# A change to a kernel

A Trainium2 kernel in raw Bass. Each change is traced through the code before it is run; then its result is given, and at the end why.

## The inputs

The reference program's inputs, by name, type and shape:

~~~text
L0_attn_x: float32 [8, 512, 128]
L0_attn_ln_g: float32 [128]
L0_attn_ln_b: float32 [128]
L0_attn_w_xproj: float32 [128, 192]
L0_attn_w_dt: float32 [64, 128]
L0_attn_b_dt: float32 [128]
L0_attn_A_log: float32 [128, 64]
L0_attn_D_ssm: float32 [128]
L0_attn_w_ssm_out: float32 [128, 128]
L0_attn_wq: float32 [128, 128]
L0_attn_wk: float32 [128, 32]
L0_attn_wv: float32 [128, 32]
L0_attn_wo: float32 [128, 128]
L0_attn_rel_bias: float32 [65, 16]
L0_attn_w_wm: float32 [128, 128]
L0_attn_b_wm: float32 [128]
L0_attn_episodic: float32 [1, 512, 16]
L0_attn_w_dc1: float32 [16, 64]
L0_attn_b_dc1: float32 [64]
L0_attn_w_dc2: float32 [64, 128]
L0_attn_b_dc2: float32 [128]
L0_attn_w_imp: float32 [128, 1]
L0_attn_b_imp: float32 [1]
L0_attn_w_conv: float32 [128, 4]
L0_attn_b_conv: float32 [128]
L0_ffn_kernel: float32 [128, 128]
L0_ffn_bias: float32 [128]
L0_ffn_a: float32 [128, 16]
L0_ffn_b: float32 [16, 128]
~~~

## The kernel

This version passes the check below. Parts that the changes do not touch are left out, as marked.

~~~python
from contextlib import ExitStack
import concourse.bass as bass
from concourse import mybir
F32 = mybir.dt.float32
BF16 = mybir.dt.bfloat16
ALU = mybir.AluOpType
ACT = mybir.ActivationFunctionType
AX = mybir.AxisListType
NB = 8
L = 512
D = 128
NT = L // 128
H, KVH, HD = 16, 4, 8
REP = H // KVH
W = 32
NBLK = L // W
# ... lines 17 to 19 left out
DTR = 64
SE = 512
CD = 16
TAPS = 4
RANK = 16
EPS = 1e-5
MASKED = -1.0e9
BIG = 3.0e38
UNITS = D // 2
# ... lines 29 to 31 left out
RELPAD = 160
# ... lines 33 to 44 left out
AT = {"project": 0, "reduce": 3, "y_start": 6, "y_copy": 5, "proj_copy": 10, "residual": 13, "aggr2": 14,
      "root2": 13, "normalise2": 16, "output": 20,
# ... lines 47 to 52 stand in the diff
BIAS_LAG, EXP_LAG, INV_LAG, NORM_LAG, PT_LAG, PT_COPY_LAG, PV_LAG, AO_COPY_LAG = 1, (2, 3), 4, 4, 9, 9, 11, 11
# ... lines 54 to 72 left out
N_Q_DMA = KVH * REP
N_V_DMA = 12
def hybrid_block_kernel(nc, x, ln_g, ln_b, w_xproj, w_dt, b_dt, A_log, D_ssm, w_ssm_out, wq, wk, wv,
# ... lines 76 to 78 left out
    with ctx:
        def sb(name, shape, dt=F32):
            return ctx.enter_context(nc.sbuf_tensor(name, shape, dt))
        def sem(name):
            return ctx.enter_context(nc.semaphore(name))
        bank = [ctx.enter_context(nc.psum_tensor(f"bank{i}", [128, 512], F32)) for i in range(8)]
        dtP, uP, yP, sP, ptP, jobP = bank[0:2], bank[2:4], bank[4], bank[5], bank[6], bank[7]
        ident = sb("ident", [128, 128])
# ... lines 87 to 93 left out
        w_dt_s = sb("w_dt_s", [DTR, D])
# ... lines 95 to 99 left out
        wo_p = sb("wo_p", [128, REP, D])
        w_ssm = sb("w_ssm", [D, D])
        w_x = sb("w_x", [D, D])
        cs_id = sb("cs_id", [D, D])
        convdiag = sb("convdiag", [D, TAPS, D])
        ddiag = sb("ddiag", [D, D])
        cols = sb("cols", [128, 8])
        g_col, b_col, bdt_col, bconv_col, bwm_col, bdc2_col, dssm_col = (cols[:, i:i + 1] for i in range(7))
        bwm_s = sb("bwm_s", [128, 1])
        bdc1_col = sb("bdc1_col", [DTR, 1])
        wconv_s = sb("wconv_s", [128, TAPS])
        alog2 = sb("alog2", [D, 2, NS])
        A_rep = sb("A_rep", [128, UNITS])
        epi = sb("epi", [128, 4, CD])
        w_dc1_s = sb("w_dc1_s", [CD, 64])
        w_dc2_s = sb("w_dc2_s", [64, D])
# ... lines 116 to 119 left out
        bias3 = sb("bias3", [128, 3, KVH, 3 * W])
        wf = sb("wf", [D, D])
# ... lines 122 to 127 left out
        fa = sb("fa", [D, RANK])
        faT = sb("faT", [RANK, D])
        fb = sb("fb", [RANK, D])
        bias_row = sb("bias_row", [1, D])
# ... lines 132 to 142 left out
        B2 = [sb(f"B2_{p}", [128, L]) for p in range(2)]
# ... lines 144 to 146 left out
        sp_t = sb("sp_t", [D, L])
        uv = sb("uv", [D, L])
        dti, dtv, res = sp_l[0:DTR, :], sp_t, (sp_e, sp_r)
        parts = [sb(f"parts{i}", [D, 3, L], BF16) for i in range(2)]
        spread = [[sb(f"spread{i}_{p}", [96, 4, L], BF16) for p in range(2)] for i in range(2)]
        qn = sb("qn", [H * HD, L])
        v_tok = sb("v_tok", [128, NT, KVH * 32])
        q4 = sb("q4", [128, NBLK, REP, W])
# ... lines 155 to 161 stand in the diff
        s_sb = sb("s_sb", [128, 2, KVH, 3 * W])
        nmax = sb("nmax", [128, 2, KVH])
        prob = sb("prob", [128, 4, KVH, 3 * W])
        psum_r = sb("psum_r", [128, 4, KVH])
        pinv = sb("pinv", [128, 4, KVH])
        probT = sb("probT", [3 * W, KVH, 128])
        ao4 = sb("ao4", [128, REP, L])
# ... lines 169 to 174 left out
        cv_v = sb("cv_v", [D, L])
        cv_a = sb("cv_a", [D, L])
        cs = sb("cs", [D, L])
        fT = sb("fT", [D, L])
        x1 = sb("x1", [128, NT, D])
        outb = sb("outb", [128, NT, D])
        st2 = sb("st2", [128, NT, 6])
# ... lines 182 to 189 stand in the diff
        rel_out = sem("rel_out")
        bias_in = sem("bias_in")
        bias_done = sem("bias_done")
        pool_zeros = sem("pool_zeros")
        w_padded = sem("w_padded")
        w_scaled = sem("w_scaled")
        const_ready = sem("const_ready")
        init = sem("init")
        dt_ready, u_ready = sem("dt_ready"), sem("u_ready")
        exp_done, dbx_done, scan_done = sem("exp_done"), sem("dbx_done"), sem("scan_done")
        prod_done, red_done, y_started, y_evac = sem("prod_done"), sem("red_done"), sem("y_started"), sem("y_evac")
        s_ready, s_max = sem("s_ready"), sem("s_max")
        p_exp, p_inv, p_norm = sem("p_exp"), sem("p_inv"), sem("p_norm")
        pt_ready, pt_evac, pv_ready, ao_evac = sem("pt_ready"), sem("pt_evac"), sem("pv_ready"), sem("ao_evac")
# ... lines 204 to 210 stand in the diff
        INDEX = {"p": PRE, "m": MEM, "t": TAIL}
        def wait(eng, s, value):
            if isinstance(value, int) and value <= 0:
                return
            eng.wait_ge(s, value)
        def job_count(fam, B, name):
            return B * COUNT[fam] + INDEX[fam][name] + 1
        def column(v):
            return v.rearrange("(p a) -> p a", a=1)
        def job_bank(front, name):
            return bank[4 + PRE[name] % 4] if front else jobP
        def wait_job(eng, fam, B, name):
            wait(eng, ready[fam], job_count(fam, B, name))
        def run_batches(eng, front, body, tail):
# ... lines 225 to 229 left out
            body(NB - 1, 1)
            tail(NB - 1, 1)
        def first(B):
            return isinstance(B, int) and B == 0
        def last(B):
            return isinstance(B, int) and B == NB - 1
        INIT = {n: i + 1 for i, n in enumerate(
            ["A_t", "A_e", "A_n", "rel_t", "rel_c",
# ... lines 238 to 244 stand in the diff
                     "u": (uv, dtv, xnT, ALU.mult)}
            o, a, b, op = steps[name]
            wait(eng, sp_step, B * N_SP + SP[name] - 1)
            eng.tensor_tensor(o[:, :], a[:, :], b[:, :], op).then_inc(sp_step, 1)
        def part_step(eng, B, name):
            i = int(name[-1])
            v = (dtv, uv)[i]
            if name[0] == "r":
                wait(eng, sp_step, B * N_SP + SP["hi1"] + i)
                eng.tensor_tensor(res[i][:, :], v[:, :], parts[i][:, 0, :], ALU.subtract).then_inc(sp_step, 1)
            else:
                wait(eng, sp_step, B * N_SP + SP["mid1"] + i)
                eng.tensor_tensor(parts[i][:, 2, :], res[i][:, :], parts[i][:, 1, :], ALU.subtract) \
# ... lines 258 to 260 left out
        def _(sp):
            def x_load(b):
                sp.dma_start(x_sb[:, b, :, :], x[b].rearrange("(t p) d -> p t d", p=128)) \
                    .then_inc(x_in[min(b, 1)], 16)
# ... lines 265 to 271 stand in the diff
                             (wv_raw[:, :, :].rearrange("d a b -> d (a b)"), wv)):
                sp.dma_start(dst, src).then_inc(w_first, 16)
                n += 1
                if n == 2:
                    for j in range(2):
# ... lines 277 to 282 stand in the diff
            flat = rel_dram.rearrange("h q k -> (h q k)")
            for v in range(3):
                for r in range(REP):
                    src = bass.AP(flat.tensor, flat.offset + r * W * RELPAD + W,
# ... lines 287 to 299 stand in the diff
                for part, made in enumerate(("hi", "mid", "lo")):
                    for i in range(2):
                        wait(sp, sp_step, B * N_SP + SP[f"{made}{i}"])
# ... lines 303 to 314 stand in the diff
                        blocks = [n for n in range(NBLK) if 0 <= n - 1 + j < NBLK and (n - 1 + j) % 4 == m]
                        t0 = (blocks[0] - 1 + j) // 4
                        sp.dma_start(vw[32 * j:32 * j + 32, blocks[0]:blocks[-1] + 1:4, :, :]
                                     .rearrange("p n g h -> p n (g h)"),
                                     v_tok[32 * m:32 * m + 32, t0:t0 + len(blocks), :]).then_inc(v_in, 16)
            def store(B, p):
                wait(sp, out_ready, B + 1)
                dst = out[B] if isinstance(B, int) else out[bass.ds(B, 1)].rearrange("a l d -> (a l) d")
                sp.dma_start(dst.rearrange("(t p) d -> p t d", p=128), outb[:, :, :]).then_inc(out_done, 16)
            run_batches(sp, front, body, store)
            sp.wait_ge(out_done, 16 * NB)
        @block.scalar
        def _(act):
# ... lines 328 to 336 left out
            act.wait_ge(const_ready, 1)
            nc.scalar.activation(relpad[:, W:W + 2 * W + 1], jobP[0:H, 0:2 * W + 1], ACT.Copy,
                                 scale=-1.0).then_inc(init, 1)
            def setup_step(s):
                if s == 0:
# ... lines 342 to 364 stand in the diff
                wait(act, ln_step, B * N_LN + LN["xa"])
# ... lines 366 to 368 left out
            def pre_job(name, B, p, front=False):
# ... lines 370 to 379 left out
                elif name == "dtpre":
                    nc.scalar.activation(sp_e[:, :], job[:, :], ACT.Abs, bias=bdt_col).then_inc(sp_step, 1)
                    nc.scalar.activation(sp_r[:, :], job[:, :], ACT.Relu, bias=bdt_col).then_inc(sp_step, 1)
                    act.wait_ge(sp_step, B * N_SP + SP["relu"])
                    act.sem_inc(done["p"], 1)
                    return
                elif name == "k":
                    for g in range(KVH):
                        ins = nc.scalar.activation(k4[32 * g:32 * g + 32, g, HALO:HALO + L],
                                                   job[32 * g:32 * g + 32, :], ACT.Copy)
                elif name == "v":
# ... lines 391 to 397 stand in the diff
                nc.scalar.activation(sp_e[:, :], sp_e[:, :], ACT.Exp, scale=-1.0).then_inc(sp_step, 1)
# ... lines 399 to 401 left out
            def high_parts(B):
                wait(act, parts_in, B * 16 * N_PARTS_DMA)
# ... lines 404 to 422 left out
            def unit_exp(B, s):
                i, q = divmod(s, 4)
                wait(act, dt_ready, B * UNITS + s + 1)
                wait(act, scan_done, B * UNITS + s - 3)
# ... lines 427 to 447 left out
            def ao_copy(B, k):
# ... lines 449 to 451 left out
                nc.scalar.activation(ao4[:, :, k * W:(k + 1) * W],
                                     ptP[:, 0:128].rearrange("p (r q) -> p r q", r=REP), ACT.Copy).then_inc(ao_evac, 1)
            def mem_exp(B, t):
# ... lines 455 to 461 left out
                act.sem_inc(done["m"], 1)
            def memT_copy(B, t):
# ... lines 464 to 466 left out
                nc.scalar.activation(mprobT[:, :, t * 128:(t + 1) * 128],
                                     jobP[:, :].rearrange("p (c t) -> p c t", c=4), ACT.Copy).then_inc(done["m"], 1)
            def conv_bias(B):
                wait_job(act, "m", B, "conv")
                nc.scalar.activation(cv_v[:, :], jobP[:, :], ACT.Identity, bias=bconv_col).then_inc(cv_step, 1)
                act.wait_ge(cv_step, B * N_CV + CV["v"])
                act.sem_inc(done["m"], 1)
            def conv_tanh(B):
                nc.scalar.activation(cv_a[:, :], cv_v[:, :], ACT.Tanh, scale=0.5).then_inc(cv_step, 1)
            def proj_copy(B):
                wait_job(act, "t", B, "proj")
                nc.scalar.activation(fT[:, :], jobP[:, :], ACT.Identity, bias=bwm_s[:, :]).then_inc(done["t"], 1)
            def zT_copy(B):
                wait_job(act, "t", B, "zT")
                nc.scalar.activation(zT[:, :], jobP[:, :], ACT.Copy).then_inc(done["t"], 1)
# ... lines 482 to 492 left out
            def body(B, p):
                for s in range(UNITS):
                    if s + AHEAD < UNITS:
                        unit_exp(B, s + AHEAD)
# ... lines 497 to 503 stand in the diff
                        if s == AT["proj_copy"]:
# ... lines 505 to 537 left out
        def _(pe):
# ... lines 539 to 543 left out
            pe.wait_ge(const_ready, 1)
            pe.wait_ge(a_in, 16 * 3)
            nc.tensor.transpose(jobP[:, 0:D], alog2[:, :, :].rearrange("p j n -> p (j n)"), ident[:, :]).then_inc(init, 1)
            pe.wait_ge(init, INIT["A_n"])
            nc.tensor.transpose(jobP[0:H, 0:2 * W + 1], rel_raw[:, :], ident[0:2 * W + 1, 0:2 * W + 1]).then_inc(init, 1)
            pe.wait_ge(init, INIT["rel_c"])
            pe.wait_ge(w_first, 16 * N_FIRST_DMA)
            def setup_step(s):
                if s == 0:
# ... lines 553 to 580 stand in the diff
            def fill(fam, B, name):
                if before[0] is not None:
                    f, b, n = before[0]
                    wait(pe, done[f], job_count(f, b, n))
# ... lines 585 to 587 left out
            def pre_job(name, B, p, front=False):
# ... lines 589 to 591 left out
                elif PRE[name] >= 4:
                    pe.wait_ge(done["p"], PRE[name] - 3)
# ... lines 594 to 599 left out
                elif name == "dti":
                    wait(pe, done["p"], job_count("p", B, "xnT"))
                    ins = mm(job[0:DTR, :], w_dti[:, :], xnT[:, :], start=True, stop=True)
                elif name == "dtpre":
                    wait(pe, done["p"], job_count("p", B, "dti"))
# ... lines 605 to 618 left out
            def unit_u(B, p, s):
                i, q = divmod(s, 4)
                wait(pe, dbx_done, B * UNITS + s - 1)
                mm(uP[s % 2][:, :], sel_bc[:, i, :, :].rearrange("k j n -> k (j n)"), spread[1][p][:, q, :],
                   start=True, stop=True).then_inc(u_ready, 1)
            def unit_dt(B, p, s):
                i, q = divmod(s, 4)
                if s == 0:
                    wait(pe, parts_in, (B + 1) * 16 * N_PARTS_DMA)
                wait(pe, exp_done, B * UNITS + s - 1)
                mm(dtP[s % 2][:, :], sel_bc[:, i, :, :].rearrange("k j n -> k (j n)"), spread[0][p][:, q, :],
                   start=True, stop=True).then_inc(dt_ready, 1)
            def front(B, p):
                for name in PRE:
                    if name == "q":
                        pe.wait_ge(const_ready, 3)
# ... lines 635 to 640 left out
            def y_start(B, p):
                if first(B):
                    pe.wait_ge(w_scaled, 1)
                wait(pe, y_evac, B)
                mm(yP[:, :], ddiag[:, :], xaT[p][:, HALO:HALO + L], start=True, stop=False,
                   skip_group_check=True).then_inc(y_started, 1)
            def reduce_group(B, i):
                wait(pe, prod_done, B * UNITS + 4 * i + 4)
# ... lines 649 to 651 left out
                ins.then_inc(red_done, 1)
# ... lines 653 to 659 stand in the diff
            def prob_transposes(B, k):
                wait(pe, p_norm, B * NBLK + k + 1)
                wait(pe, ao_evac, B * NBLK + k)
                for g in range(KVH):
                    ins = nc.tensor.transpose(ptP[0:3 * W, g * 128:(g + 1) * 128], prob[:, k % 4, g, :], ident[:, :])
                ins.then_inc(pt_ready, 1)
            def values(B, p, k):
                if k == 0:
                    wait(pe, v_in, (B + 1) * 16 * N_V_DMA)
# ... lines 669 to 690 left out
            def project(B, p, n):
# ... lines 692 to 697 left out
                elif n < 6:
                    wait(pe, done["m"], job_count("m", B, "pt3"))
# ... lines 700 to 707 left out
            def tail_job(name, B, p):
                fill("t", B, name)
                if name == "back":
                    wait(pe, done["t"], job_count("t", B, "proj"))
# ... lines 712 to 715 left out
                else:
                    wait(pe, done["t"], job_count("t", B, "zT"))
# ... lines 718 to 722 left out
            def body(B, p):
                before[0] = ("p", B, "v")
                for s in range(UNITS):
                    if s < UNITS - 1:
# ... lines 727 to 729 left out
                    if s + AHEAD < UNITS:
                        unit_dt(B, p, s + AHEAD)
# ... lines 732 to 738 stand in the diff
                        if 0 <= s - AT["project"] < N_PROJ:
# ... lines 740 to 774 left out
        def _(dve):
            v = nc.vector
            def pad_weights():
                dve.wait_ge(const_ready, 2)
# ... lines 779 to 808 stand in the diff
                    v.tensor_scalar(wsc[:, 1:2], wsc[:, 3:4], 7.0, None, ALU.mult)
                    v.tensor_scalar(wsc[:, 2:3], wsc[:, 0:1], 1.0 / 7.0, None, ALU.mult).then_inc(init, 1)
                    dve.wait_ge(init, INIT["w_s"])
                    v.tensor_scalar(wf_abs[:, :], wf[:, :], wsc[:, 1:2], ROUND, ALU.mult, ALU.add).then_inc(init, 1)
                    dve.wait_ge(init, INIT["w_q1"])
# ... lines 814 to 820 stand in the diff
                dve.wait_ge(x_in[0], 16)
                if not first(B):
                    dve.wait_ge(x_in[1], 16 * (NB - 1))
# ... lines 824 to 848 left out
            def front(B, p):
# ... lines 850 to 855 left out
                for name in ("log1p", "dt", "u"):
# ... lines 857 to 873 stand in the diff
                wait(dve, p_exp, B * NBLK + k - 1)
            def bias_and_max(B, k):
                row = 0 if k == 0 else 2 if k == NBLK - 1 else 1
                for g in range(KVH):
                    ins = v.tensor_tensor_reduce(s_sb[:, k % 2, g, :], sP[:, g * 3 * W:(g + 1) * 3 * W],
                                                 bias3[:, row, g, :], 1.0, BIG, ALU.add, ALU.min,
# ... lines 880 to 894 left out
            def conv_gate(B):
                wait(dve, cv_step, B * N_CV + CV["tanh"])
                wait(dve, ready["t"], B * N_TAIL - N_TAIL + 1)
                v.scalar_tensor_tensor(cs[:, :], cv_a[:, :], 1.0, cv_v[:, :], ALU.add, ALU.mult).then_inc(cv_step, 1)
            def residual(B):
# ... lines 900 to 903 left out
                dve.sem_inc(done["t"], 1)
# ... lines 905 to 909 left out
            def aggr2(B):
# ... lines 911 to 913 left out
                dve.wait_ge(l2_step, B * N_L2 + L2["aggr"])
# ... lines 915 to 927 stand in the diff
                dve.sem_inc(done["t"], 1)
            def body(B, p):
                for s in range(UNITS):
# ... lines 931 to 935 left out
                    if s == AT["aggr2"] and not first(B):
                        stats2_there(B - 1)
                    unit_input(B, p, s)
# ... lines 939 to 945 stand in the diff
                    k = block_at(s, INV_LAG)
# ... lines 947 to 983 left out
        def _(pool):
# ... lines 985 to 988 left out
            g.memset(ident[:, :], 0.0).then_inc(pool_zeros, 1)
            pool.wait_ge(pool_zeros, 1)
            g.affine_select(out=ident[:, :], in_=ident[:, :], compare_op=ALU.not_equal, fill=1.0, base=0,
                            pattern=[[-1, 128]], channel_multiplier=1).then_inc(const_ready, 1)
            def other_constants():
                g.memset(wo_p[:, :, :], 0.0)
                g.memset(wv_p[:, :, :], 0.0)
                g.memset(wk_p[:, :, :], 0.0).then_inc(const_ready, 1)
# ... lines 997 to 1014 left out
                for j in range(2):
# ... lines 1016 to 1018 left out
                    if j == 0:
                        ins.then_inc(pool_zeros, 1)
# ... lines 1021 to 1044 stand in the diff
                               (rr2, vr[:, :], mhalf, ALU.pow))[n]
                wait(pool, ln_step, B * N_LN + LN["ve"] + n)
                g.tensor_tensor(o[:, :], a, b[:, :], op).then_inc(ln_step, 1)
            def front(B, p):
# ... lines 1049 to 1055 stand in the diff
                    wait(pool, red_done, B * GROUPS + s // 4 - 1)
                g.tensor_tensor(prod[:, s % 8, :], hst[:, s % 4, :], C2[p][:, :], ALU.mult).then_inc(prod_done, 1)
            def prob_norm(B, k):
                wait(pool, p_inv, B * NBLK + k + 1)
                g.tensor_tensor(prob[:, k % 4, :, :], prob[:, k % 4, :, :],
                                pinv[:, k % 4, :].unsqueeze(2).to_broadcast([128, KVH, 3 * W]), ALU.mult) \
# ... lines 1062 to 1107 left out
~~~

## The check

Each version is built for the chip and then run in the instruction-level simulator with its race detector on. The run must end, and the outputs must be finite and agree with the reference within bounds. A version can fail by a data race, a semaphore race, a deadlock, NaN or inf, wrong values, a read of memory that it has not written, or a refusal by the build. The simulator fills memory that was never written with NaN and refuses most reads of bytes that still belong to an earlier tile.

## Change 1, to the kernel above

~~~diff
--- before.py
+++ after.py
@@ -47,6 +47,7 @@
       "ln_stats": 3, "ln_aggr": 4, "ln_root": 4, "ln_apply": 11, "scale_xn": 13,
       "softplus_logs": 25, "rounding": 26, "log1p": 26, "dt": 28, "u": 29, "high": 34,
       "r0": 33, "r1": 34, "mid": 39, "lo0": 39, "lo1": 40, "tanh": 37, "gate": 40}
+SETUP_AT = 5
 M_MAX_LAG, M_EXP_LAG, M_NORM_LAG = 1, 2, 3
 SC_FIRST, SC_STEP = 0, 34
 SCORES_AT = {(SC_FIRST + SC_STEP * k) // 10: k for k in range(NBLK)}
@@ -155,7 +156,7 @@
         k4 = sb("k4", [128, KVH, LP])
         vw = sb("vw", [3 * W, NBLK, KVH, 32])
         dA = sb("dA", [128, 4, L])
-        dbx = sb("dbx", [128, 2, L])
+        dbx = sb("dbx", [128, 3, L])
         hst = sb("hst", [128, 4, L])
         prod = sb("prod", [128, 8, L])
         yT = sb("yT", [D, L])
@@ -182,8 +183,7 @@
         mv2 = sb("mv2", [128, NT, 2])
         vz = sb("vz", [128, NT])
         rz = sb("rz", [128, NT])
-        z = sb("z", [128, NT, D])
-        zT = fT
+        zT, z = fT, outb
         x_in = [sem(f"x_in{i}") for i in range(2)]
         w_first, w_in = sem("w_first"), sem("w_in")
         a_in = sem("a_in")
@@ -204,7 +204,8 @@
         ready = {f: sem(f"{f}_job_ready") for f in "pmt"}
         done = {f: sem(f"{f}_job_done") for f in "pmt"}
         ln_step, sp_step, cv_step, l2_step = sem("ln_step"), sem("sp_step"), sem("cv_step"), sem("l2_step")
-        parts_in, q_in, v_in = sem("parts_in"), sem("q_in"), sem("v_in")
+        parts_in, v_in = sem("parts_in"), sem("v_in")
+        q0_in, q_in = sem("q0_in"), sem("q_in")
         m_max, m_exp, m_inv, m_norm = sem("m_max"), sem("m_exp"), sem("m_inv"), sem("m_norm")
         out_ready, out_done = sem("out_ready"), sem("out_done")
         COUNT = {"p": N_PRE, "m": N_MEM, "t": N_TAIL}
@@ -238,7 +239,20 @@
              "epi_t", "epi_c", "hid", "gelu", "dec", "dec_c", "dec_s", "dec_t", "dec_m",
              "w_abs", "w_max", "w_maxt", "w_max1", "w_bc", "w_c", "w_r", "w_s", "w_q1", "w_q2", "w_q3",
              "fa_t", "fa_c", "ab", "W2"])}
-        N_FIRST_DMA, N_W_DMA = 12, 19
+        N_FIRST_DMA, N_W_DMA = 13, 18
+        def spread_heads(eng, B):
+            wait(eng, done["p"], job_count("p", B, "q"))
+            for g in range(KVH):
+                for r in range(REP):
+                    h = g * REP + r
+                    eng.dma_start(q4[32 * g:32 * g + HD, :, r, :],
+                                  qn[h * HD:(h + 1) * HD, :].rearrange("p (n q) -> p n q", q=W)) \
+                        .then_inc(q0_in if first(B) else q_in, 16)
+        def wait_heads(eng, B):
+            if first(B):
+                eng.wait_ge(q0_in, 16 * N_Q_DMA)
+            else:
+                wait(eng, q_in, B * 16 * N_Q_DMA)
         def softplus_step(eng, B, name):
             steps = {"log1p": (sp_l, sp_l, sp_t, ALU.subtract),
                      "dt": (dtv, sp_l, sp_r, ALU.add),
@@ -265,7 +279,7 @@
             x_load(0)
             n = 0
             for dst, src in ((g_col, column(ln_g)), (b_col, column(ln_b)), (w_dti[:, :], w_xproj[:, 0:DTR]),
-                             (w_dt_s[:, :], w_dt), (bdt_col, column(b_dt)),
+                             (w_dt_s[:, :], w_dt), (bdt_col, column(b_dt)), (dssm_col, column(D_ssm)),
                              (w_B2[:, 0, :], w_xproj[:, DTR:DTR + NS]), (w_B2[:, 1, :], w_xproj[:, DTR:DTR + NS]),
                              (w_C2[:, 0, :], w_xproj[:, DTR + NS:]), (w_C2[:, 1, :], w_xproj[:, DTR + NS:]),
                              (wq_s[:, :], wq), (wk_raw[:, :, :].rearrange("d a b -> d (a b)"), wk),
@@ -277,6 +291,8 @@
                         sp.dma_start(alog2[:, j, :], A_log).then_inc(a_in, 16)
             assert n == N_FIRST_DMA
             sp.dma_start(rel_raw[:, :], rel_bias).then_inc(a_in, 16)
+            for b in range(1, NB):
+                x_load(b)
             sp.wait_ge(init, INIT["rel_c"])
             sp.dma_start(rel_dram, relpad[:, :].unsqueeze(1).to_broadcast([H, W, RELPAD])).then_inc(rel_out, 16)
             sp.wait_ge(rel_out, 16)
@@ -287,13 +303,28 @@
                                   [[RELPAD - 1, W], [REP * W * RELPAD, KVH], [1, 3 * W]])
                     sp.dma_start(bias3[r * W:(r + 1) * W, v, :, :], src).then_inc(bias_in, 16)
             def body(B, p):
-                if first(B):
-                    for b in range(1, NB):
-                        x_load(b)
                 if not first(B):
                     store(B - 1, 1 - p)
                 if not last(B):
                     front(B + 1, 1 - p)
+            def load_weights():
+                n = 0
+                for dst, src in ((bconv_col, column(b_conv)), (bwm_col, column(b_wm)), (bdc2_col, column(b_dc2)),
+                                 (wconv_s[:, :], w_conv),
+                                 (epi[:, :, :], episodic[0].rearrange("(c p) k -> p c k", p=128)),
+                                 (w_dc1_s[:, :], w_dc1), (bdc1_col[:, :], column(b_dc1)), (w_dc2_s[:, :], w_dc2),
+                                 (wf[:, :], ffn_w), (fa[:, :], ffn_a), (fb[:, :], ffn_b),
+                                 (bias_row[:, :], ffn_bias.rearrange("(a n) -> a n", a=1)),
+                                 (w_ssm[:, :], w_ssm_out), (w_x[:, :], w_wm)):
+                    sp.dma_start(dst, src).then_inc(w_in, 16)
+                    n += 1
+                sp.wait_ge(const_ready, 2)
+                for g in range(KVH):
+                    sp.dma_start(wo_p[32 * g:32 * g + HD, :, :],
+                                 wo[g * REP * HD:(g + 1) * REP * HD, :].rearrange("(r h) e -> h r e", r=REP)) \
+                        .then_inc(w_in, 16)
+                    n += 1
+                assert n == N_W_DMA
             def front(B, p):
                 wait(sp, u_ready, (B - 1) * UNITS)
                 wait(sp, dt_ready, (B - 1) * UNITS)
@@ -303,12 +334,10 @@
                         for c in range(4):
                             sp.dma_start(spread[i][p][32 * part:32 * part + 32, c, :],
                                          parts[i][32 * c:32 * c + 32, part, :]).then_inc(parts_in, 16)
-                wait(sp, done["p"], job_count("p", B, "q"))
-                for g in range(KVH):
-                    for r in range(REP):
-                        h = g * REP + r
-                        sp.dma_start(q4[32 * g:32 * g + HD, :, r, :],
-                                     qn[h * HD:(h + 1) * HD, :].rearrange("p (n q) -> p n q", q=W)).then_inc(q_in, 16)
+                if not first(B):
+                    spread_heads(sp, B)
+                if first(B):
+                    load_weights()
                 wait(sp, done["p"], job_count("p", B, "v"))
                 for j in range(3):
                     for m in range(4):
@@ -342,23 +371,23 @@
                     act.wait_ge(w_in, 16 * N_W_DMA)
                     act.wait_ge(init, INIT["epi_t"])
                     nc.scalar.activation(epiT, jobP[0:CD, :], ACT.Copy).then_inc(init, 1)
-                if s == 2:
+                if s == 1:
                     act.wait_ge(init, INIT["hid"])
                     nc.scalar.activation(hidT, jobP[0:64, :], ACT.Gelu, bias=bdc1_col[:, :]).then_inc(init, 1)
-                if s == 4:
+                if s == 2:
                     act.wait_ge(init, INIT["dec"])
                     nc.scalar.activation(decT, jobP[:, :], ACT.Identity, bias=bdc2_col).then_inc(init, 1)
                     act.wait_ge(init, INIT["dec_c"])
                     nc.scalar.activation(decTs[:, :], decT, ACT.Copy, scale=float(D) ** -0.5).then_inc(init, 1)
-                if s == 6:
+                if s == 3:
                     act.wait_ge(init, INIT["dec_t"])
                     nc.scalar.activation(dec_m[:, :, :].rearrange("p c d -> p (c d)"), jobP[:, :], ACT.Copy,
                                          scale=RW_MEM * MEM_MIX).then_inc(init, 1)
                     nc.scalar.activation(wf_abs[:, :], wf[:, :], ACT.Abs).then_inc(init, 1)
-                if s == 10:
+                if s == 5:
                     act.wait_ge(init, INIT["w_bc"])
                     nc.scalar.activation(wsc[:, 0:1], jobP[:, 0:1], ACT.Copy).then_inc(init, 1)
-                if s == 12:
+                if s == 6:
                     act.wait_ge(init, INIT["fa_t"])
                     nc.scalar.activation(faT[:, :], jobP[0:RANK, 0:D], ACT.Copy).then_inc(init, 1)
             def scale_xn(B):
@@ -391,7 +420,8 @@
                     wait(act, v_in, B * 16 * N_V_DMA)
                     ins = nc.scalar.activation(v_tok[:, :, :].rearrange("p t h -> p (t h)"), job[:, :], ACT.Copy)
                 else:
-                    wait(act, q_in, B * 16 * N_Q_DMA)
+                    if not first(B):
+                        wait_heads(act, B - 1)
                     ins = nc.scalar.activation(qn[:, :], job[:, :], ACT.Copy, scale=-float(HD) ** -0.5)
                 ins.then_inc(done["p"], 1)
             def softplus_logs(B):
@@ -497,7 +527,7 @@
                     elif not last(B):
                         unit_exp(B + 1, s + AHEAD - UNITS)
                     if first(B):
-                        setup_step(s)
+                        setup_step(s - SETUP_AT)
                     else:
                         if s == AT["y_copy"]:
                             y_copy(B - 1)
@@ -553,28 +583,28 @@
                     pe.wait_ge(w_in, 16 * N_W_DMA)
                     wait(pe, done["p"], job_count("p", 0, "v"))
                     transposes([epi[:, c, :] for c in range(4)], CD, 128).then_inc(init, 1)
-                if s == 2:
+                if s == 1:
                     pe.wait_ge(init, INIT["epi_c"])
                     mm(jobP[0:64, :], w_dc1_s[:, :], epiT, start=True, stop=True).then_inc(init, 1)
-                if s == 4:
+                if s == 2:
                     pe.wait_ge(init, INIT["gelu"])
                     mm(jobP[:, :], w_dc2_s[:, :], hidT, start=True, stop=True).then_inc(init, 1)
-                if s == 6:
+                if s == 3:
                     pe.wait_ge(init, INIT["dec_s"])
                     transposes([decT[:, c * 128:(c + 1) * 128] for c in range(4)], 128, 128).then_inc(init, 1)
-                if s == 8:
+                if s == 4:
                     pe.wait_ge(init, INIT["w_max"])
                     nc.tensor.transpose(jobP[0:1, 0:D], wmax[:, :], ident[:, :]).then_inc(init, 1)
-                if s == 10:
+                if s == 5:
                     pe.wait_ge(init, INIT["w_max1"])
                     mm(jobP[:, 0:1], ones_row[:, :], wmax1[:, :], start=True, stop=True).then_inc(init, 1)
-                if s == 12:
+                if s == 6:
                     pe.wait_ge(init, INIT["w_q3"])
                     nc.tensor.transpose(jobP[0:RANK, 0:D], fa[:, :], ident[:, :]).then_inc(init, 1)
-                if s == 13:
+                if s == 7:
                     pe.wait_ge(init, INIT["fa_c"])
                     mm(jobP[:, 0:D], faT[:, :], fb[:, :], start=True, stop=True).then_inc(init, 1)
-                if s == 14:
+                if s == 8:
                     pe.wait_ge(init, INIT["W2"])
                     pe.wait_ge(w_scaled, 2)
             before = [None]
@@ -653,7 +683,7 @@
             def scores(B, p, k):
                 if k == 0:
                     wait(pe, done["p"], job_count("p", B, "k"))
-                    wait(pe, q_in, (B + 1) * 16 * N_Q_DMA)
+                    wait_heads(pe, B)
                 wait(pe, s_max, B * NBLK + k)
                 mm(sP[:, 0:KVH * 3 * W], q4[:, k, :, :].rearrange("p r q -> p (r q)"), k4[:, :, k * W:k * W + 3 * W],
                    start=True, stop=True).then_inc(s_ready, 1)
@@ -732,7 +762,7 @@
                     elif not last(B):
                         unit_dt(B + 1, 1 - p, s + AHEAD - UNITS)
                     if first(B):
-                        setup_step(s)
+                        setup_step(s - SETUP_AT)
                     else:
                         if s == AT["reduce"]:
                             reduce_group(B - 1, GROUPS - 1)
@@ -779,30 +809,30 @@
                 dve.wait_ge(w_first, 16 * N_FIRST_DMA)
                 v.tensor_copy(wv_p[:, :, 0:HD], wv_raw[:, :, :])
                 v.tensor_copy(wk_p[:, :, 0:HD], wk_raw[:, :, :]).then_inc(w_padded, 1)
+                v.tensor_scalar(ddiag[:, :], ident[:, :], dssm_col, None, ALU.mult).then_inc(w_scaled, 1)
+            def finish_bias():
+                dve.wait_ge(bias_in, 16 * 3 * REP)
+                v.memset(bias3[:, 0, :, 0:W], -MASKED)
+                v.memset(bias3[:, 2, :, 2 * W:3 * W], -MASKED).then_inc(bias_done, 1)
+                dve.wait_ge(bias_done, 1)
             def setup_step(s):
-                if s == 0:
-                    dve.wait_ge(bias_in, 16 * 3 * REP)
-                    v.memset(bias3[:, 0, :, 0:W], -MASKED)
-                    v.memset(bias3[:, 2, :, 2 * W:3 * W], -MASKED).then_inc(bias_done, 1)
-                    dve.wait_ge(bias_done, 1)
-                if s == 2:
+                if s == 1:
                     dve.wait_ge(w_in, 16 * N_W_DMA)
                     v.tensor_scalar(wo_p[:, :, :], wo_p[:, :, :], RW_ATTN, None, ALU.mult)
                     v.tensor_scalar(w_ssm[:, :], w_ssm[:, :], RW_SSM, None, ALU.mult)
                     v.scalar_tensor_tensor(w_x[:, :], w_x[:, :], RW_MEM, ident[:, :], ALU.mult, ALU.add)
                     v.tensor_scalar(cs_id[:, :], ident[:, :], 0.5 * RW_CONV, None, ALU.mult)
                     v.tensor_scalar(bwm_s[:, :], bwm_col, RW_MEM, None, ALU.mult)
-                    v.tensor_scalar(ddiag[:, :], ident[:, :], dssm_col, None, ALU.mult).then_inc(w_scaled, 1)
                     for k in range(TAPS):
                         ins = v.tensor_scalar(convdiag[:, k, :], ident[:, :], wconv_s[:, k:k + 1], None, ALU.mult)
                     ins.then_inc(w_scaled, 1)
-                if s == 6:
+                if s == 3:
                     dve.wait_ge(init, INIT["w_abs"])
                     v.tensor_reduce(wmax[:, :], wf_abs[:, :], AX.X, ALU.max).then_inc(init, 1)
-                if s == 8:
+                if s == 4:
                     dve.wait_ge(init, INIT["w_maxt"])
                     v.tensor_reduce(wmax1[:, :], jobP[0:1, 0:D], AX.X, ALU.max).then_inc(init, 1)
-                if s == 10:
+                if s == 5:
                     dve.wait_ge(init, INIT["w_c"])
                     v.reciprocal(wsc[:, 3:4], wsc[:, 0:1]).then_inc(init, 1)
                     dve.wait_ge(init, INIT["w_r"])
@@ -814,7 +844,7 @@
                     v.tensor_scalar(wf_abs[:, :], wf_abs[:, :], ROUND, 7.0, ALU.subtract, ALU.min).then_inc(init, 1)
                     dve.wait_ge(init, INIT["w_q2"])
                     v.tensor_scalar(wf_abs[:, :], wf_abs[:, :], -8.0, wsc[:, 2:3], ALU.max, ALU.mult).then_inc(init, 1)
-                if s == 13:
+                if s == 7:
                     dve.wait_ge(init, INIT["ab"])
                     v.tensor_tensor(W2[:, :], wf_abs[:, :], jobP[:, 0:D], ALU.add).then_inc(init, 1)
             def ln_stats(B):
@@ -857,17 +887,18 @@
                     softplus_step(v, B, name)
                 for name in ("r0", "r1", "lo0", "lo1"):
                     part_step(v, B, name)
+                finish_bias()
             def unit_input(B, p, s):
                 if s == 0:
                     wait(dve, done["p"], job_count("p", B, "C"))
                 wait(dve, u_ready, B * UNITS + s + 1)
-                wait(dve, scan_done, B * UNITS + s - 1)
-                v.tensor_tensor(dbx[:, s % 2, :], uP[s % 2][:, :], B2[p][:, :], ALU.mult).then_inc(dbx_done, 1)
+                wait(dve, scan_done, B * UNITS + (s - 2 if s else 0))
+                v.tensor_tensor(dbx[:, s % 3, :], uP[s % 2][:, :], B2[p][:, :], ALU.mult).then_inc(dbx_done, 1)
             def unit_scan(B, s):
                 wait(dve, exp_done, B * UNITS + s + 1)
                 wait(dve, dbx_done, B * UNITS + s + 1)
                 wait(dve, prod_done, B * UNITS + s - 3)
-                v.tensor_tensor_scan(hst[:, s % 4, :], dA[:, s % 4, :], dbx[:, s % 2, :], 0.0, ALU.mult,
+                v.tensor_tensor_scan(hst[:, s % 4, :], dA[:, s % 4, :], dbx[:, s % 3, :], 0.0, ALU.mult,
                                      ALU.add).then_inc(scan_done, 1)
             def scores_there(B, k):
                 wait(dve, s_ready, B * NBLK + k + 1)
@@ -915,13 +946,13 @@
                 v.tensor_scalar(vz[:, :], mv2[:, :, 1], EPS, None, ALU.add).then_inc(l2_step, 1)
             def normalise2(B):
                 wait(dve, l2_step, B * N_L2 + L2["r"])
+                wait(dve, out_done, B * 16)
                 for t in range(NT):
                     ins = v.tensor_scalar(z[:, t, :], x1[:, t, :], mv2[:, t, 0:1], rz[:, t:t + 1], ALU.subtract,
                                           ALU.mult)
                 ins.then_inc(l2_step, 1)
             def output(B):
                 wait_job(dve, "t", B, "ffn")
-                wait(dve, out_done, B * 16)
                 v.tensor_tensor(outb[:, :, :], jobP[:, :].rearrange("p (t d) -> p t d", t=NT), x1[:, :, :], ALU.add) \
                     .then_inc(out_ready, 1)
                 dve.wait_ge(out_ready, B + 1)
@@ -939,7 +970,7 @@
                     if s >= 1:
                         unit_scan(B, s - 1)
                     if first(B):
-                        setup_step(s)
+                        setup_step(s - SETUP_AT)
                     k = block_at(s, BIAS_LAG)
                     if k is not None:
                         bias_and_max(B, k)
@@ -1021,24 +1052,6 @@
                         turn += 1
                         pool.wait_ge(pool_zeros, turn)
                 ins.then_inc(const_ready, 1)
-            def load_weights():
-                n = 0
-                for dst, src in ((bconv_col, column(b_conv)), (bwm_col, column(b_wm)), (bdc2_col, column(b_dc2)),
-                                 (dssm_col, column(D_ssm)), (wconv_s[:, :], w_conv),
-                                 (epi[:, :, :], episodic[0].rearrange("(c p) k -> p c k", p=128)),
-                                 (w_dc1_s[:, :], w_dc1), (bdc1_col[:, :], column(b_dc1)), (w_dc2_s[:, :], w_dc2),
-                                 (wf[:, :], ffn_w), (fa[:, :], ffn_a), (fb[:, :], ffn_b),
-                                 (bias_row[:, :], ffn_bias.rearrange("(a n) -> a n", a=1)),
-                                 (w_ssm[:, :], w_ssm_out), (w_x[:, :], w_wm)):
-                    pool.dma_start(dst, src).then_inc(w_in, 16)
-                    n += 1
-                pool.wait_ge(const_ready, 2)
-                for g in range(KVH):
-                    pool.dma_start(wo_p[32 * g:32 * g + HD, :, :],
-                                 wo[g * REP * HD:(g + 1) * REP * HD, :].rearrange("(r h) e -> h r e", r=REP)) \
-                        .then_inc(w_in, 16)
-                    n += 1
-                assert n == N_W_DMA
             def ln_root_step(B, n):
                 o, a, b, op = ((rr, ve[:, :], mhalf, ALU.pow), (vr, mv[:, :, 1], rr, ALU.mult),
                                (vr, vr[:, :], rr, ALU.mult), (vr, vr[:, :], eps_t, ALU.add),
@@ -1049,7 +1062,7 @@
                 for n in range(5):
                     ln_root_step(B, n)
                 other_constants()
-                load_weights()
+                spread_heads(pool, B)
             def unit_product(B, p, s):
                 wait(pool, scan_done, B * UNITS + s + 1)
                 if s % 4 == 0:
~~~

### Trace

1. Hunks in order.
 - `SETUP_AT = 5` is new.
 - `dbx` grows from 2 to 3 slots.
 - `z` loses its own tile and becomes `outb`.
 - `q0_in` is a new semaphore beside `q_in`.
 - `N_FIRST_DMA, N_W_DMA` go from 12, 19 to 13, 18; `spread_heads` and `wait_heads` are added.
 - The `dssm_col` load joins the `w_first` list; the `x_load(b)` calls for b 1..7 move before the `rel_c` wait.
 - `load_weights` moves from Pool to SP, inside `front(0)`; batch 0's q spread moves from SP to Pool.
 - The `setup_step` numbers on ACT, PE and DVE become consecutive and are called with `s - SETUP_AT`.
 - `ddiag` moves into `pad_weights`; the `bias3` memsets move into `finish_bias`, at the end of DVE `front`.
 - `unit_input` and `unit_scan` use `s % 3`; the `out_done` wait moves from `output` to `normalise2`.

2. Counts. The first list now holds g, b, dti, dt_s, bdt, dssm, B2 twice, C2 twice, wq, wk and wv, which is 13; both PE and DVE wait for 16 * 13 by name. The `load_weights` list holds 14 entries plus 4 `wo_p` pieces, which is 18. Both asserts hold.

3. Space. `dbx` gains 512 * 4 = 2048 bytes per partition, and the old `z` gave back NT * D * 4 = 4 * 128 * 4 = 2048. The net is zero. One semaphore more is small against the 256 on the core, of which some are reserved.

4. `dbx` slots. Can unit s overwrite a slot whose scan is pending? Unit 3 takes slot 0, last read by scan 0, and waits `scan_done` >= 1. Unit 30 also takes slot 0 and waits 28, so scan 27 is over. Unit 63 takes slot 0 and waits 61, so scan 60 is over.
 Batch edge: unit 63 used slot 0 (63 = 3 * 21), and unit 0 of the next batch takes slot 0 again. A plain s-2 would wait B*64-2, too little; `(s - 2 if s else 0)` waits for B*64, all scans. Units 1 and 2 take slots last used by 61 and 62, covered by that earlier wait on the same queue. The scan reads `s % 3` after `dbx_done`, the same slot.

5. Can the stronger wait at s = 0 deadlock? It needs scan 63 of the previous batch issued earlier on DVE. The loop issues `unit_scan(B, s - 1)` for s >= 1, so it reaches 62; the issue of 63 falls in omitted lines. Nothing printed puts it after the next batch's `unit_input(.., 0)`, so no cycle is shown.

6. `uP` is still two banks; `unit_u` waits `dbx_done` B*64 + s-1, meaning dbx s-2 has read its bank. The third `dbx` slot does not alter that.

7. `z = outb`. Could `normalise2(B)` overwrite `outb` while the store of B-1 reads it? `wait(dve, out_done, B * 16)` demands B full stores. Could `output(B)` overwrite z before PE reads it? `output` waits for the `ffn` job, which follows `wait(pe, done["t"], job_count("t", B, "zT"))`, and that count comes from `zT_copy`, after the transposes of z. `output` reads `jobP` and `x1`, not z. Dropping its own `out_done` wait is covered by the one in `normalise2` earlier on DVE.
 Deadlock check: `normalise2(B)` needs store(B-1), which SP issues in body(B), while `normalise2(B)` runs in body(B+1) or the tail. `out_ready` B for that store comes from `output(B-1)`, earlier on DVE. No cycle.

8. Q heads. Batch 0: Pool waits for the `q` job, then issues 16 DMAs on `q0_in`; `scores` waits 16 * 16 = 256 there. Batch 1: SP spreads on `q_in`, and `scores` waits 1 * 256; batch 7 waits 7 * 256. ACT, before overwriting `qn`, calls `wait_heads(act, B - 1)`: for B = 1 that is integer 0 and reaches `q0_in`; for B = 2 it asks `q_in` >= 256, which is heads of batch 1. Each value is a full count of everything issued on that semaphore so far, so partial increments of two batches cannot meet it.
 The Pool call has no `first` guard. Pool's `front` unconditionally runs `other_constants()`, whose `const_ready` counts are one-shot, so it belongs to batch 0.

9. Does Pool waiting for `done["p"]` close a cycle? PE needs `const_ready` 3 before `q`; Pool's `ln_root_step` calls and `other_constants()` precede `spread_heads(pool, B)`. `unit_product` comes later, and DVE needs `prod_done` only in its body. The zeroing of `q4`, if among the omitted constants before that third count, is ordered through `const_ready` 3 and the q job.

10. Weights on SP. `wo_p` is zeroed by Pool; SP has `sp.wait_ge(const_ready, 2)` before its pieces, and that count sits on the third memset of `other_constants`. Completion order matters here: the Trainium skill's GPSIMD page calls the queue strict FIFO per Q7 core, and each core handles its own partitions, so a core finishes its wo_p share before its wk_p share. Readers: PE and ACT wait `w_in` 16 * 18 at setup 0, DVE at setup 1, before `wo_p`, `wf`, `wconv_s`, `epi` or `fa` are touched.
 SP reaches these loads after the parts, which need DVE's `lo1`; DVE then runs `finish_bias`, whose `bias_in` loads SP issued before `front`. PE's `w_in` wait is at unit 5, after its own front. No ring.

11. `ddiag` in `pad_weights`: it reads `dssm_col` after `w_first` 16 * 13 and `ident` after `const_ready` 2. It makes `w_scaled` 1, which `y_start(0)` waits for. The convdiag increment makes 2 and stays last on DVE, so PE's `w_scaled, 2` still covers `wo_p`, `w_ssm` and the rest.

12. `finish_bias` keeps `bias_in` 16 * 12 before the memsets and `bias_done` before any `bias_and_max`. The `x_load` calls write distinct `x_sb[:, b]` slots, and `x_in[1]` is awaited at 16 * 7.

13. Setup at units 5..13, now one unit apart. `init` order: PE epi_t, ACT epi_c (unit 5); hid, gelu (6); dec, dec_c, dec_s (7); dec_t, dec_m, w_abs, w_max (8); w_maxt, w_max1 (9); w_bc, w_c, then DVE's w_r to w_q3 (10); fa_t, fa_c (11); ab, W2 (12); PE waits W2 (13). Each wait names the immediately preceding increment or an earlier one, so one chain results.
 Stall test at unit 10: PE needs w_max1, from DVE unit 9; PE's `unit_u` for unit 11 needs dbx 9, which is DVE unit 9 input or an earlier step if indexed lower, not DVE unit 10's setup. DVE unit 10 has issued input 10 and scan 9 before it waits for w_c. No visible inversion. The last setup shifts from unit 14 to 13, so later `jobP` jobs are not met earlier by setup.

14. Where `epiT`, `hidT` and `decT` live is omitted; with `decT` last read at unit 8 rather than 6, an overlay cannot be checked.

15. Weighing: the riskiest new access is `normalise2` writing `outb`, closed by `wait(dve, out_done, B * 16)`; next is `dbx` slot 0 at the batch edge, closed by `(s - 2 if s else 0)`. No printed line leads to a failure; omitted overlays carry the remaining risk. The forecast is that the version passes.

Verdict before the run: it passes the check (chance of passing: 83 in 100).

### Result

The version passed the check.

## Why change 1 passed

A near version failed with a data race:

~~~text
PsumBankConflict: PSUM bank conflict (core 0): DVE READ(bank7) and the earlier PE WRITE(bank7) both use PSUM bank 7, partitions 0-31, and nothing orders them: the earlier instruction is PE instruction #98 and engine DVE is only synchronized with PE instructions through #90.
Prior Instruction I-2898 :  PE Matmult out=[dt.float32@bank7_set+384:[[512, 128], [1, 128]]] in=[dt.float32@ident_set:[[128, 128], [1, 128]], dt.float32@xa_set+384:[[512, 128], [1, 128]]] start_tensor_calc=True stop_tensor_calc=True is_transpose=True tile_size=(128, 128) tile_position=(0, 0)  update:S[p_job_ready]++1
[cut]
~~~

From that version to this one (the hunks that bear on the fault; 11 others are left out):

~~~diff
--- before.py
+++ after.py
@@ -48,5 +48,5 @@
       "softplus_logs": 25, "rounding": 26, "log1p": 26, "dt": 28, "u": 29, "high": 34,
       "r0": 33, "r1": 34, "mid": 39, "lo0": 39, "lo1": 40, "tanh": 37, "gate": 40}
-SETUP_AT = 6
+SETUP_AT = 5
 M_MAX_LAG, M_EXP_LAG, M_NORM_LAG = 1, 2, 3
 SC_FIRST, SC_STEP = 0, 34
@@ -577,26 +584,26 @@
                     wait(pe, done["p"], job_count("p", 0, "v"))
                     transposes([epi[:, c, :] for c in range(4)], CD, 128).then_inc(init, 1)
-                if s == 2:
+                if s == 1:
                     pe.wait_ge(init, INIT["epi_c"])
                     mm(jobP[0:64, :], w_dc1_s[:, :], epiT, start=True, stop=True).then_inc(init, 1)
-                if s == 4:
+                if s == 2:
                     pe.wait_ge(init, INIT["gelu"])
                     mm(jobP[:, :], w_dc2_s[:, :], hidT, start=True, stop=True).then_inc(init, 1)
-                if s == 6:
+                if s == 3:
                     pe.wait_ge(init, INIT["dec_s"])
                     transposes([decT[:, c * 128:(c + 1) * 128] for c in range(4)], 128, 128).then_inc(init, 1)
-                if s == 8:
+                if s == 4:
                     pe.wait_ge(init, INIT["w_max"])
                     nc.tensor.transpose(jobP[0:1, 0:D], wmax[:, :], ident[:, :]).then_inc(init, 1)
-                if s == 10:
+                if s == 5:
                     pe.wait_ge(init, INIT["w_max1"])
                     mm(jobP[:, 0:1], ones_row[:, :], wmax1[:, :], start=True, stop=True).then_inc(init, 1)
-                if s == 12:
+                if s == 6:
                     pe.wait_ge(init, INIT["w_q3"])
                     nc.tensor.transpose(jobP[0:RANK, 0:D], fa[:, :], ident[:, :]).then_inc(init, 1)
-                if s == 13:
+                if s == 7:
                     pe.wait_ge(init, INIT["fa_c"])
                     mm(jobP[:, 0:D], faT[:, :], fb[:, :], start=True, stop=True).then_inc(init, 1)
-                if s == 14:
+                if s == 8:
                     pe.wait_ge(init, INIT["W2"])
                     pe.wait_ge(w_scaled, 2)
@@ -820,11 +827,11 @@
                         ins = v.tensor_scalar(convdiag[:, k, :], ident[:, :], wconv_s[:, k:k + 1], None, ALU.mult)
                     ins.then_inc(w_scaled, 1)
-                if s == 6:
+                if s == 3:
                     dve.wait_ge(init, INIT["w_abs"])
                     v.tensor_reduce(wmax[:, :], wf_abs[:, :], AX.X, ALU.max).then_inc(init, 1)
-                if s == 8:
+                if s == 4:
                     dve.wait_ge(init, INIT["w_maxt"])
                     v.tensor_reduce(wmax1[:, :], jobP[0:1, 0:D], AX.X, ALU.max).then_inc(init, 1)
-                if s == 10:
+                if s == 5:
                     dve.wait_ge(init, INIT["w_c"])
                     v.reciprocal(wsc[:, 3:4], wsc[:, 0:1]).then_inc(init, 1)
@@ -838,5 +845,5 @@
                     dve.wait_ge(init, INIT["w_q2"])
                     v.tensor_scalar(wf_abs[:, :], wf_abs[:, :], -8.0, wsc[:, 2:3], ALU.max, ALU.mult).then_inc(init, 1)
-                if s == 13:
+                if s == 7:
                     dve.wait_ge(init, INIT["ab"])
                     v.tensor_tensor(W2[:, :], wf_abs[:, :], jobP[:, 0:D], ALU.add).then_inc(init, 1)
~~~

The tightest place is bank 7, `jobP`. Batch 0's setup chain uses it, and so do batch 1's pre jobs during the same body. `before[0] = ("p", B, "v")` makes `fill` wait for the preceding job's `done`, not for setup. What closes the setup chain on PE is its last step, `pe.wait_ge(init, INIT["W2"])`.

Here `SETUP_AT = 5` and that step is `s == 8`, so PE waits at unit 13. The kernel before the change waited at unit 14. Every setup reader of `jobP` precedes `W2` in the `init` chain, so PE work issued after that wait cannot meet one.

The near version had `SETUP_AT = 6` with the old numbers up to 14, so PE waited for `W2` only at unit 20. The lines that place batch 1's pre jobs are left out, but the message shows one inside that span: PE #98 is a transpose of `xa` into bank 7 that updates `p_job_ready`, while DVE is synchronized only through PE #90.

The DVE reader is likely the `wmax1` reduction of `jobP[0:1, 0:D]` at unit 14: the message does not name it, but its partitions 0-31 fit that one-partition read. The deciding rule, from the PSUM page and the message, is that two engines on one bank and quadrant must be ordered.

On a chip. No chip run of this version is shown, and a pass in the simulator leaves that open.

The trace in hindsight. The forecast was right. Step 13 decided it: the setup steps run at units 5 to 13 and the last one moves from unit 14 to 13, so setup does not hold `jobP` longer than before. It did not ask when batch 1's first `jobP` job is issued, and step 15 ranked `outb` and `dbx` as riskier than bank 7.

Step 10 is false in its source: "the Trainium skill's GPSIMD page calls the queue strict FIFO per Q7 core". That wording stands on the TensorE page; the GPSIMD page says a core starts instruction N+1 once its share of N is finished.

Steps 5 and 14 rested on left-out lines: the place of scan 63 and the homes of `epiT`, `hidT` and `decT`. The simulator pass settles both doubts for this run.

To carry over. When a one-time setup chain that shares a PSUM bank with pipelined jobs is moved or restaged, compute the loop index of its last bank access and closing wait, and compare it with the first later job on that bank that does not wait on the chain.
